# A change to a kernel

A Trainium2 kernel in Tile. Each change is traced through the code before it is run; then its result is given, and at the end why.

## The inputs

From the reference program:

~~~python
kernel_name = 'mk_cond_seq_d2_seqx_r2_ed7e4c'
~~~

The reference program's inputs, by name, type and shape:

~~~text
x: float32 [128, 128, 1024]
itok_B_1_2: int32 [128]
L0_cond_W_down: float32 [3, 1024, 512]
L0_cond_b_down: float32 [3, 512]
L0_cond_W_up: float32 [3, 512, 1024]
L0_cond_b_up: float32 [3, 1024]
L0_cond_gamma: float32 [3, 1024]
L0_cond_beta: float32 [3, 1024]
L1_cond_W_down: float32 [3, 1024, 512]
L1_cond_b_down: float32 [3, 512]
L1_cond_W_up: float32 [3, 512, 1024]
L1_cond_b_up: float32 [3, 1024]
L1_cond_ln_w: float32 [3, 1024]
L1_cond_ln_b: float32 [3, 1024]
~~~

## The kernel

This version passes the check below.

~~~python
from contextlib import ExitStack
import concourse.bass as bass
import concourse.tile as tile
from concourse import mybir
from concourse.bass import ds, ts
from concourse.masks import make_identity
from concourse._compat import with_exitstack
F32 = mybir.dt.float32
I32 = mybir.dt.int32
AF = mybir.ActivationFunctionType
ALU = mybir.AluOpType
ENG = mybir.EngineType
P = 128
BANK = 512
LN_EPS = 1e-05
@with_exitstack
def kernel_body(
    ctx: ExitStack,
    tc: tile.TileContext,
    x: bass.AP,
    itok: bass.AP,
    layers: list,
    out: bass.AP,
):
    nc = tc.nc
    B, S, H = x.shape
    R, _, K = layers[0][0].shape
    NH = H // P
    NK = K // P
    NB = H // BANK
    assert S == P and K == BANK and H % BANK == 0
    const = ctx.enter_context(tc.tile_pool(name="const", bufs=1))
    wpool = ctx.enter_context(tc.tile_pool(name="weights", bufs=1))
    work = ctx.enter_context(tc.tile_pool(name="work", bufs=2))
    small = ctx.enter_context(tc.tile_pool(name="small", bufs=3))
    psum = ctx.enter_context(tc.tile_pool(name="psum", bufs=2, space=bass.MemoryType.PSUM))
    dram = ctx.enter_context(tc.tile_pool(name="mid", bufs=1, space=bass.MemoryType.DRAM))
    mid = [dram.tile([S, H], F32, tag=f"mid{b}", name=f"mid{b}") for b in range(B)]
    jobs = [(layer, b) for layer in range(len(layers)) for b in range(B)]
    raw = const.tile([1, B], I32, name="raw")
    nc.sync.dma_start(raw, itok.rearrange("(o b) -> o b", o=1))
    low = const.tile([1, B], F32, name="low")
    nc.vector.tensor_scalar(low, raw, float(-R), float(R - 1), ALU.max, ALU.min)
    wrap = const.tile([1, B], F32, name="wrap")
    nc.vector.tensor_scalar(wrap, low, 0.0, float(R), ALU.is_lt, ALU.mult)
    idx = const.tile([1, B], I32, name="idx")
    nc.vector.tensor_tensor(idx, low, wrap, ALU.add)
    ident = const.tile([P, P], F32, name="ident")
    make_identity(nc, ident)
    mhalf = const.tile([P, 1], F32, name="mhalf")
    nc.vector.memset(mhalf, -0.5)
    def load_rows(v, tag):
        t = wpool.tile([P, R, v.shape[1]], F32, tag=tag, name=tag)
        nc.sync.dma_start(t, v.rearrange("(o r) n -> o r n", o=1).to_broadcast((P, R, v.shape[1])))
        return t
    def load_down(layer):
        w, bias = layers[layer][0], layers[layer][1]
        bd = load_rows(bias, "bd")
        tiles = []
        for c in range(NH):
            t = wpool.tile([P, R, K], F32, tag="wd", name=f"wd{layer}_{c}", bufs=NH + 2)
            nc.sync.dma_start(t, w[:, ts(c, P), :].rearrange("r p n -> p r n"))
            tiles.append(t)
        return tiles, bd
    def load_up(layer):
        w, bias, gamma, beta = layers[layer][2:]
        tiles = []
        for c in range(NK):
            t = wpool.tile([P, R, H], F32, tag="wu", name=f"wu{layer}_{c}", bufs=NK)
            nc.sync.dma_start(t, w[:, ts(c, P), :].rearrange("r p n -> p r n"))
            tiles.append(t)
        return tiles, load_rows(bias, "bu"), load_rows(gamma, "gamma"), load_rows(beta, "beta")
    def load_x(job):
        layer, b = job
        t = work.tile([P, H], F32, tag="x", name=f"x{layer}_{b}", bufs=4)
        nc.sync.dma_start(t, x[b] if layer == 0 else mid[b])
        return t
    def role_of(b):
        return nc.values_load(
            idx[0:1, b : b + 1],
            engines=[ENG.PE, ENG.DVE, ENG.Pool],
            min_val=0,
            max_val=R - 1,
            skip_runtime_bounds_check_because="idx is clamped to 0..R-1 on the chip",
        )
    def down(job, xt, weights):
        layer, b = job
        wd, bd = weights
        r = role_of(b)
        xT = work.tile([P, NH, P], F32, tag="xT", name=f"xT{layer}_{b}")
        for q in range(NB):
            pt = psum.tile([P, BANK // P, P], F32, tag="pt", name=f"pt{layer}_{b}_{q}")
            for j in range(BANK // P):
                nc.tensor.transpose(pt[:, j, :], xt[:, ts(q * (BANK // P) + j, P)], ident)
            nc.scalar.copy(xT[:, ts(q, BANK // P), :], pt)
        ph = psum.tile([P, K], F32, tag="ph", name=f"ph{layer}_{b}")
        for c in range(NH):
            nc.tensor.matmul(
                ph, xT[:, c, :], wd[c][:, ds(r, 1), :], start=(c == 0), stop=(c == NH - 1)
            )
        h = work.tile([P, K], F32, tag="h", name=f"h{layer}_{b}")
        nc.vector.tensor_tensor(h, ph, bd[:, ds(r, 1), :], ALU.add)
        nc.scalar.activation(h, h, AF.Gelu)
        return r, h
    def up(job, xt, r, h, weights):
        layer, b = job
        wu, bu, gamma, beta = weights
        nc.gpsimd.tensor_tensor(xt, xt, bu[:, ds(r, 1), :], ALU.add)
        pt = psum.tile([P, NK, P], F32, tag="pt", name=f"hp{layer}_{b}")
        for c in range(NK):
            nc.tensor.transpose(pt[:, c, :], h[:, ts(c, P)], ident)
        hT = work.tile([P, NK, P], F32, tag="hT", name=f"hT{layer}_{b}")
        nc.vector.tensor_copy(hT, pt)
        stats = small.tile([P, NB, 6], F32, tag="stats", name=f"stats{layer}_{b}")
        for n in range(NB):
            pu = psum.tile([P, BANK], F32, tag="pu", name=f"pu{layer}_{b}_{n}", bufs=4)
            for c in range(NK):
                nc.tensor.matmul(
                    pu,
                    hT[:, c, :],
                    wu[c][:, ds(r, 1), ts(n, BANK)],
                    start=(c == 0),
                    stop=(c == NK - 1),
                )
            y = xt[:, ts(n, BANK)]
            nc.vector.tensor_tensor(y, y, pu, ALU.add)
            nc.vector.bn_stats(stats[:, n, :], y)
        mv = small.tile([P, 2], F32, tag="mv", name=f"mv{layer}_{b}")
        nc.vector.bn_aggr(mv, stats)
        rstd = small.tile([P, 1], F32, tag="rstd", name=f"rstd{layer}_{b}")
        nc.vector.tensor_scalar_add(rstd, mv[:, 1:2], LN_EPS)
        nc.gpsimd.tensor_tensor(rstd, rstd, mhalf, ALU.pow)
        nc.vector.scalar_tensor_tensor(
            xt, xt, mv[:, 0:1], gamma[:, ds(r, 1), :], ALU.subtract, ALU.mult
        )
        o = work.tile([P, H], F32, tag="o", name=f"o{layer}_{b}")
        nc.vector.scalar_tensor_tensor(o, xt, rstd, beta[:, ds(r, 1), :], ALU.mult, ALU.add)
        nc.gpsimd.dma_start(mid[b] if layer == 0 else out[b], o)
    AHEAD = 2
    xs = {}
    wdown, wup = {}, {}
    pending = None
    for i, job in enumerate(jobs):
        layer = job[0]
        for n in range(i, min(i + AHEAD, len(jobs) - 1) + 1):
            if n not in xs:
                xs[n] = load_x(jobs[n])
        if layer not in wdown:
            wdown[layer] = load_down(layer)
        r, h = down(job, xs[i], wdown[layer])
        if pending is not None:
            up(*pending, wup[pending[0][0]])
        if layer not in wup:
            wup[layer] = load_up(layer)
        pending = (job, xs[i], r, h)
    up(*pending, wup[pending[0][0]])
_INS = [
    "x", "itok_B_1_2",
    "L0_cond_W_down", "L0_cond_b_down", "L0_cond_W_up", "L0_cond_b_up", "L0_cond_gamma", "L0_cond_beta",
    "L1_cond_W_down", "L1_cond_b_down", "L1_cond_W_up", "L1_cond_b_up", "L1_cond_ln_w", "L1_cond_ln_b",
]
def kernel(**inputs):
    import numpy as _np
    import concourse.bacc as _bacc
    import concourse.tile as _tile
    from concourse import mybir as _mybir
    from concourse.bass_utils import run_bass_kernel_spmd as _run
    nc = _bacc.Bacc("TRN2", target_bir_lowering=False, num_devices=1)
    arrays, args = {}, []
    for name in _INS:
        a = _np.ascontiguousarray(inputs[name])
        arrays[f"in_{name}_dram"] = a
        args.append(nc.dram_tensor(f"in_{name}_dram", a.shape, _mybir.dt.from_np(a.dtype), kind="ExternalInput").ap())
    shape = inputs["x"].shape
    out = nc.dram_tensor("out_0_dram", shape, F32, kind="ExternalOutput").ap()
    with _tile.TileContext(nc) as tc:
        kernel_body(tc, args[0], args[1], [args[2:8], args[8:14]], out)
    r = _run(nc, [arrays], core_ids=[0])
    return r.results[0]["out_0_dram"]
~~~

## The check

Each version is built for the chip and then run in the instruction-level simulator with its race detector on. The run must end, and the outputs must be finite and agree with the reference within bounds. A version can fail by a data race, a semaphore race, a deadlock, NaN or inf, wrong values, a read of memory that it has not written, or a refusal by the build. The simulator fills memory that was never written with NaN and refuses most reads of bytes that still belong to an earlier tile. Tile gives a tile its slot at its first write; tiles of one tag take their slots in the order in which the code first writes them, while other ready work may be reordered; a deadlock over slots is found when the kernel is built.

## Change 1, to the kernel above

~~~diff
--- before.py
+++ after.py
@@ -3,15 +3,16 @@
 import concourse.tile as tile
 from concourse import mybir
 from concourse.bass import ds, ts
-from concourse.masks import make_identity
 from concourse._compat import with_exitstack
 F32 = mybir.dt.float32
 I32 = mybir.dt.int32
 AF = mybir.ActivationFunctionType
 ALU = mybir.AluOpType
 ENG = mybir.EngineType
+AX = mybir.AxisListType
 P = 128
-BANK = 512
+SQ = 32
+NQ = P // SQ
 LN_EPS = 1e-05
 @with_exitstack
 def kernel_body(
@@ -25,135 +26,423 @@
     nc = tc.nc
     B, S, H = x.shape
     R, _, K = layers[0][0].shape
-    NH = H // P
-    NK = K // P
-    NB = H // BANK
-    assert S == P and K == BANK and H % BANK == 0
+    assert S == P and B == P and H == 2 * K and R == 3
+    NPAIR = (B - R + 1) // 2
+    W = H
+    FIRST = ["B11", "B21", "T3", "B22", "T1", "T2", "T4"]
+    ORDER = ["B11", "B21", "T2", "T1", "T3", "B22", "T4"]
     const = ctx.enter_context(tc.tile_pool(name="const", bufs=1))
     wpool = ctx.enter_context(tc.tile_pool(name="weights", bufs=1))
     work = ctx.enter_context(tc.tile_pool(name="work", bufs=2))
     small = ctx.enter_context(tc.tile_pool(name="small", bufs=3))
     psum = ctx.enter_context(tc.tile_pool(name="psum", bufs=2, space=bass.MemoryType.PSUM))
     dram = ctx.enter_context(tc.tile_pool(name="mid", bufs=1, space=bass.MemoryType.DRAM))
-    mid = [dram.tile([S, H], F32, tag=f"mid{b}", name=f"mid{b}") for b in range(B)]
-    jobs = [(layer, b) for layer in range(len(layers)) for b in range(B)]
-    raw = const.tile([1, B], I32, name="raw")
-    nc.sync.dma_start(raw, itok.rearrange("(o b) -> o b", o=1))
-    low = const.tile([1, B], F32, name="low")
-    nc.vector.tensor_scalar(low, raw, float(-R), float(R - 1), ALU.max, ALU.min)
-    wrap = const.tile([1, B], F32, name="wrap")
-    nc.vector.tensor_scalar(wrap, low, 0.0, float(R), ALU.is_lt, ALU.mult)
-    idx = const.tile([1, B], I32, name="idx")
-    nc.vector.tensor_tensor(idx, low, wrap, ALU.add)
-    ident = const.tile([P, P], F32, name="ident")
-    make_identity(nc, ident)
-    mhalf = const.tile([P, 1], F32, name="mhalf")
+    NI = NPAIR + 1
+    hd = [dram.tile([2, S, K], F32, tag=f"hd{n}", name=f"hd{n}") for n in range(NI)]
+    mid = [dram.tile([2, S, H], F32, tag=f"mid{n}", name=f"mid{n}") for n in range(NI)]
+    scratch = {
+        (layer, up): {
+            t: dram.tile([P, R, W], F32, tag=f"{t}_{layer}{up}", name=f"{t}_{layer}{up}")
+            for t in ("T1", "T2", "T3", "T4")
+        }
+        for layer in range(2)
+        for up in (0, 1)
+    }
+    def flat(tag, bufs, name, size=2048):
+        return work.tile([P, size], F32, tag=tag, name=name, bufs=bufs)
+    def block_rows(layer, up, name, q, r):
+        w = layers[layer][2 if up else 0]
+        rows, cols = w.shape[1] // NQ, w.shape[2] // 2
+        k, n = int(name[1]) - 1, int(name[2]) - 1
+        src = w[r, ds(q * rows + k * rows // 2, rows // 2), ts(n, cols)]
+        return src.rearrange("(j i) c -> i j c", i=SQ)
+    def load_block(dst, layer, up, name, roles):
+        cols = layers[layer][2 if up else 0].shape[2] // 2
+        for q in range(NQ):
+            for k, r in enumerate(roles):
+                nc.sync.dma_start(
+                    dst[ts(q, SQ), k].rearrange("p (j c) -> p j c", c=cols),
+                    block_rows(layer, up, name, q, r),
+                )
+    def weight_tile(name):
+        return wpool.tile([P, R, W], F32, tag="w", name=name, bufs=8)
+    def table(v, tag):
+        t = wpool.tile([P, R, v.shape[1]], F32, tag=tag, name=tag)
+        nc.scalar.dma_start(t, v.rearrange("(o r) n -> o r n", o=1).to_broadcast((P, R, v.shape[1])))
+        return t
+    def first_weights():
+        t = {}
+        for name in ("B11", "B21", "B12", "B22"):
+            t[name] = weight_tile(name + "_00")
+            load_block(t[name], 0, 0, name, range(R))
+        return t
+    def first_sums(t):
+        for name in ("T1", "T2", "T4"):
+            t[name] = weight_tile(name + "_00")
+        for r in range(R):
+            nc.vector.tensor_tensor(t["T1"][:, r], t["B12"][:, r], t["B11"][:, r], ALU.subtract)
+            nc.vector.tensor_tensor(t["T2"][:, r], t["B22"][:, r], t["T1"][:, r], ALU.subtract)
+        for r in range(R):
+            nc.vector.tensor_tensor(t["B12"][:, r], t["B22"][:, r], t["B12"][:, r], ALU.subtract)
+            nc.vector.tensor_tensor(t["T4"][:, r], t["B21"][:, r], t["T2"][:, r], ALU.subtract)
+        t["T3"] = t.pop("B12")
+    def later_sums(layer, up, r):
+        u = wpool.tile([P, 3, W], F32, tag="gamma", name="sums_u")
+        v = wpool.tile([P, 3, W], F32, tag="beta", name="sums_v")
+        for k, name in enumerate(("B11", "B12", "B22")):
+            load_block(u[:, k : k + 1], layer, up, name, [r])
+        load_block(v[:, 0:1], layer, up, "B21", [r])
+        nc.vector.tensor_tensor(v[:, 1], u[:, 1], u[:, 0], ALU.subtract)
+        nc.vector.tensor_tensor(v[:, 2], u[:, 2], v[:, 1], ALU.subtract)
+        nc.vector.tensor_tensor(u[:, 1], u[:, 2], u[:, 1], ALU.subtract)
+        nc.vector.tensor_tensor(v[:, 0], v[:, 0], v[:, 2], ALU.subtract)
+        for name, src in (("T1", v[:, 1]), ("T2", v[:, 2]), ("T3", u[:, 1]), ("T4", v[:, 0])):
+            nc.sync.dma_start(scratch[layer, up][name][:, r], src)
+    def load_weight(t, layer, up, name):
+        t[name] = weight_tile(f"{name}_{layer}{up}")
+        if name[0] == "B":
+            load_block(t[name], layer, up, name, range(R))
+        else:
+            nc.sync.dma_start(t[name], scratch[layer, up][name])
+    area = flat("s", 3, "sorting", 1792)
+    used = [0]
+    def f32(shape, name):
+        n = 1
+        for k in shape[1:]:
+            n *= k
+        piece = area[:, used[0] : used[0] + n]
+        used[0] += n
+        if len(shape) == 3:
+            piece = piece.rearrange("p (a b) -> p a b", b=shape[2])
+        return piece
+    def clamped(raw, shape, name):
+        low = f32(shape, name)
+        nc.vector.tensor_scalar(low, raw, float(-R), float(R - 1), ALU.max, ALU.min)
+        wrap = f32(shape, name)
+        nc.vector.tensor_scalar(wrap, low, 0.0, float(R), ALU.is_lt, ALU.mult)
+        nc.vector.tensor_tensor(low, low, wrap, ALU.add)
+        return low
+    raw_row = const.tile([P, B], I32, name="raw_row")
+    nc.sync.dma_start(raw_row, itok.rearrange("(o b) -> o b", o=1).to_broadcast((P, B)))
+    raw_col = const.tile([P, 1], I32, name="raw_col")
+    nc.sync.dma_start(raw_col, itok.rearrange("(b o) -> b o", o=1))
+    weights = first_weights()
+    iota_i = const.tile([P, B], I32, name="iota_i")
+    nc.gpsimd.iota(iota_i, [[1, B]], base=0, channel_multiplier=0)
+    iota_c = const.tile([P, 1], I32, name="iota_c")
+    nc.gpsimd.iota(iota_c, [[0, 1]], base=0, channel_multiplier=1)
+    iota_row, iota_col = f32([P, B], "iota_row"), f32([P, 1], "iota_col")
+    nc.vector.tensor_copy(iota_row, iota_i)
+    nc.vector.tensor_copy(iota_col, iota_c)
+    mhalf = const.tile([P, 2], F32, name="mhalf")
     nc.vector.memset(mhalf, -0.5)
-    def load_rows(v, tag):
-        t = wpool.tile([P, R, v.shape[1]], F32, tag=tag, name=tag)
-        nc.sync.dma_start(t, v.rearrange("(o r) n -> o r n", o=1).to_broadcast((P, R, v.shape[1])))
+    role_row = clamped(raw_row, [P, B], "role_row")
+    role_col = clamped(raw_col, [P, 1], "role_col")
+    eq, lower = f32([P, B], "eq"), f32([P, B], "lower")
+    nc.vector.tensor_scalar(eq, role_row, role_col, None, ALU.is_equal)
+    nc.vector.tensor_scalar(lower, iota_row, iota_col, None, ALU.is_lt)
+    nc.vector.tensor_tensor(lower, lower, eq, ALU.mult)
+    rank = f32([P, 1], "rank")
+    nc.vector.tensor_reduce(rank, lower, AX.X, ALU.add)
+    count = f32([P, R], "count")
+    for r in range(R):
+        hit = f32([P, B], f"hit{r}")
+        nc.vector.tensor_scalar(hit, role_row, float(r), None, ALU.is_equal)
+        nc.vector.tensor_reduce(count[:, r : r + 1], hit, AX.X, ALU.add)
+    count_i = const.tile([P, R], I32, name="count_i")
+    nc.vector.tensor_copy(count_i, count)
+    odd_i = const.tile([P, R], I32, name="odd_i")
+    nc.vector.tensor_scalar(odd_i, count_i, 1, None, ALU.bitwise_and)
+    odd, even = f32([P, R], "odd"), f32([P, R], "even")
+    nc.vector.tensor_copy(odd, odd_i)
+    nc.vector.tensor_tensor(even, count, odd, ALU.subtract)
+    own = f32([P, 3], "own")
+    nc.vector.memset(own, 0.0)
+    pref = f32([P, R, 3], "pref")
+    nc.vector.memset(pref, 0.0)
+    sel = f32([P, R], "sel")
+    for r in range(R):
+        nc.vector.tensor_copy(pref[:, r, 0:1], even[:, r : r + 1])
+        if r:
+            nc.vector.tensor_tensor(
+                pref[:, r, 1:2], pref[:, r - 1, 1:2], even[:, r - 1 : r], ALU.add
+            )
+            nc.vector.tensor_tensor(
+                pref[:, r, 2:3], pref[:, r - 1, 2:3], odd[:, r - 1 : r], ALU.add
+            )
+        nc.vector.tensor_scalar(sel[:, r : r + 1], role_col, float(r), None, ALU.is_equal)
+        nc.vector.scalar_tensor_tensor(
+            own, pref[:, r], sel[:, r : r + 1], own, ALU.mult, ALU.add
+        )
+    slot, left, move = f32([P, 1], "slot"), f32([P, 1], "left"), f32([P, 1], "move")
+    nc.vector.tensor_tensor(slot, own[:, 1:2], rank, ALU.add)
+    nc.vector.tensor_tensor(left, rank, own[:, 0:1], ALU.is_ge)
+    nc.vector.scalar_tensor_tensor(
+        move, own[:, 2:3], float(B - R + 1), slot, ALU.add, ALU.subtract
+    )
+    nc.vector.scalar_tensor_tensor(slot, move, left, slot, ALU.mult, ALU.add)
+    onehot = f32([P, B], "onehot")
+    nc.vector.tensor_scalar(onehot, iota_row, slot, None, ALU.is_equal)
+    def gathered(col, name):
+        wide = f32([P, SQ], name + "_wide")
+        nc.vector.tensor_copy(wide, col.to_broadcast((P, SQ)))
+        ps = psum.tile([P, 512], F32, tag="e", name=name + "_ps", bufs=2)
+        nc.tensor.matmul(ps[0:SQ, 0:B], wide, onehot, start=True, stop=True)
+        t = const.tile([1, B], I32, name=name)
+        nc.vector.tensor_copy(t, ps[0:1, 0:B])
         return t
-    def load_down(layer):
-        w, bias = layers[layer][0], layers[layer][1]
-        bd = load_rows(bias, "bd")
-        tiles = []
-        for c in range(NH):
-            t = wpool.tile([P, R, K], F32, tag="wd", name=f"wd{layer}_{c}", bufs=NH + 2)
-            nc.sync.dma_start(t, w[:, ts(c, P), :].rearrange("r p n -> p r n"))
-            tiles.append(t)
-        return tiles, bd
-    def load_up(layer):
-        w, bias, gamma, beta = layers[layer][2:]
-        tiles = []
-        for c in range(NK):
-            t = wpool.tile([P, R, H], F32, tag="wu", name=f"wu{layer}_{c}", bufs=NK)
-            nc.sync.dma_start(t, w[:, ts(c, P), :].rearrange("r p n -> p r n"))
-            tiles.append(t)
-        return tiles, load_rows(bias, "bu"), load_rows(gamma, "gamma"), load_rows(beta, "beta")
-    def load_x(job):
-        layer, b = job
-        t = work.tile([P, H], F32, tag="x", name=f"x{layer}_{b}", bufs=4)
-        nc.sync.dma_start(t, x[b] if layer == 0 else mid[b])
-        return t
-    def role_of(b):
+    perm = gathered(iota_col, "perm")
+    role = gathered(role_col, "role")
+    def reg(t, s, engines, top):
         return nc.values_load(
-            idx[0:1, b : b + 1],
-            engines=[ENG.PE, ENG.DVE, ENG.Pool],
+            t[0:1, s : s + 1],
+            engines=engines,
             min_val=0,
-            max_val=R - 1,
-            skip_runtime_bounds_check_because="idx is clamped to 0..R-1 on the chip",
+            max_val=top,
+            skip_runtime_bounds_check_because="computed on the chip, always in this range",
         )
-    def down(job, xt, weights):
-        layer, b = job
-        wd, bd = weights
-        r = role_of(b)
-        xT = work.tile([P, NH, P], F32, tag="xT", name=f"xT{layer}_{b}")
-        for q in range(NB):
-            pt = psum.tile([P, BANK // P, P], F32, tag="pt", name=f"pt{layer}_{b}_{q}")
-            for j in range(BANK // P):
-                nc.tensor.transpose(pt[:, j, :], xt[:, ts(q * (BANK // P) + j, P)], ident)
-            nc.scalar.copy(xT[:, ts(q, BANK // P), :], pt)
-        ph = psum.tile([P, K], F32, tag="ph", name=f"ph{layer}_{b}")
-        for c in range(NH):
+    def roles(n, engines):
+        if n < NPAIR:
+            r = reg(role, 2 * n, engines, R - 1)
+            return [r, r]
+        return [reg(role, 2 * n + s, engines, R - 1) for s in range(2)]
+    def samples(n, engine):
+        return [reg(perm, 2 * n + s, [engine], B - 1) for s in range(2)]
+    def quartered(t, srcs):
+        for s, src in enumerate(srcs):
+            n = src.shape[-1] // NQ
+            for q in range(NQ):
+                nc.sync.dma_start(
+                    t[s][ts(q, SQ)], src[:, ts(q, n)].rearrange("(a t) c -> t a c", t=SQ)
+                )
+    def x_of(layer, n, engine):
+        if layer:
+            return [mid[n][s] for s in range(2)]
+        return [x[ds(i, 1)].rearrange("o s h -> (o s) h") for i in samples(n, engine)]
+    def winograd_sums(dst, a):
+        half = a.shape[2] // 2
+        a11, a12, a21, a22 = (a[:, i, ts(k, half)] for i in range(2) for k in range(2))
+        nc.gpsimd.tensor_tensor(dst[:, 1], a11, a21, ALU.subtract)
+        nc.gpsimd.tensor_tensor(a21, a21, a22, ALU.add)
+        nc.gpsimd.tensor_tensor(dst[:, 0], a21, a11, ALU.subtract)
+        nc.gpsimd.tensor_tensor(dst[:, 2], a12, dst[:, 0], ALU.subtract)
+    def product(ps, a, w, r, cols, start):
+        n = a.shape[1]
+        for j in range(n):
             nc.tensor.matmul(
-                ph, xT[:, c, :], wd[c][:, ds(r, 1), :], start=(c == 0), stop=(c == NH - 1)
-            )
-        h = work.tile([P, K], F32, tag="h", name=f"h{layer}_{b}")
-        nc.vector.tensor_tensor(h, ph, bd[:, ds(r, 1), :], ALU.add)
-        nc.scalar.activation(h, h, AF.Gelu)
-        return r, h
-    def up(job, xt, r, h, weights):
-        layer, b = job
-        wu, bu, gamma, beta = weights
-        nc.gpsimd.tensor_tensor(xt, xt, bu[:, ds(r, 1), :], ALU.add)
-        pt = psum.tile([P, NK, P], F32, tag="pt", name=f"hp{layer}_{b}")
-        for c in range(NK):
-            nc.tensor.transpose(pt[:, c, :], h[:, ts(c, P)], ident)
-        hT = work.tile([P, NK, P], F32, tag="hT", name=f"hT{layer}_{b}")
-        nc.vector.tensor_copy(hT, pt)
-        stats = small.tile([P, NB, 6], F32, tag="stats", name=f"stats{layer}_{b}")
-        for n in range(NB):
-            pu = psum.tile([P, BANK], F32, tag="pu", name=f"pu{layer}_{b}_{n}", bufs=4)
-            for c in range(NK):
-                nc.tensor.matmul(
-                    pu,
-                    hT[:, c, :],
-                    wu[c][:, ds(r, 1), ts(n, BANK)],
-                    start=(c == 0),
-                    stop=(c == NK - 1),
-                )
-            y = xt[:, ts(n, BANK)]
-            nc.vector.tensor_tensor(y, y, pu, ALU.add)
-            nc.vector.bn_stats(stats[:, n, :], y)
-        mv = small.tile([P, 2], F32, tag="mv", name=f"mv{layer}_{b}")
-        nc.vector.bn_aggr(mv, stats)
-        rstd = small.tile([P, 1], F32, tag="rstd", name=f"rstd{layer}_{b}")
-        nc.vector.tensor_scalar_add(rstd, mv[:, 1:2], LN_EPS)
-        nc.gpsimd.tensor_tensor(rstd, rstd, mhalf, ALU.pow)
-        nc.vector.scalar_tensor_tensor(
-            xt, xt, mv[:, 0:1], gamma[:, ds(r, 1), :], ALU.subtract, ALU.mult
-        )
-        o = work.tile([P, H], F32, tag="o", name=f"o{layer}_{b}")
-        nc.vector.scalar_tensor_tensor(o, xt, rstd, beta[:, ds(r, 1), :], ALU.mult, ALU.add)
-        nc.gpsimd.dma_start(mid[b] if layer == 0 else out[b], o)
-    AHEAD = 2
-    xs = {}
-    wdown, wup = {}, {}
-    pending = None
-    for i, job in enumerate(jobs):
-        layer = job[0]
-        for n in range(i, min(i + AHEAD, len(jobs) - 1) + 1):
-            if n not in xs:
-                xs[n] = load_x(jobs[n])
-        if layer not in wdown:
-            wdown[layer] = load_down(layer)
-        r, h = down(job, xs[i], wdown[layer])
-        if pending is not None:
-            up(*pending, wup[pending[0][0]])
-        if layer not in wup:
-            wup[layer] = load_up(layer)
-        pending = (job, xs[i], r, h)
-    up(*pending, wup[pending[0][0]])
+                ps[:, 0:cols],
+                a[:, j],
+                w[:, ds(r, 1), ts(j, cols)],
+                start=start and j == 0,
+                stop=j == n - 1,
+                skip_group_check=True,
+            )
+    def add(o, ps, v, cols, accum=None):
+        if accum is None:
+            nc.vector.tensor_tensor(o, ps[:, 0:cols], v, ALU.add)
+        else:
+            nc.vector.scalar_tensor_tensor(
+                o, ps[:, 0:cols], 1.0, v, ALU.mult, ALU.add, accum_out=accum
+            )
+    def item_products(tag, n, a, sums, w, rr, cols, first, y, acc):
+        half = a.shape[2] // 2
+        bank = lambda t, k: psum.tile([P, 512], F32, tag=t, name=f"{t}{tag}", bufs=k)
+        A = lambda i, k: a[:, i, ts(k, half)]
+        steps = []
+        if n < NPAIR:
+            r = rr[0]
+            ps = {}
+            def s1():
+                ps["b"] = bank("b", 3)
+                product(ps["b"], A(0, 0), w["B11"], r, cols, True)
+                add(y(0, 0), ps["b"], first(0, 0), cols)
+            def s2():
+                ps["a"] = bank("a", 2)
+                product(ps["a"], A(0, 1), w["B21"], r, cols, True)
+                add(y(0, 0), ps["a"], y(0, 0), cols, acc(0, 0))
+            def s3():
+                product(ps["b"], sums[:, 0], w["T2"], r, cols, False)
+                add(y(0, 1), ps["b"], first(0, 1), cols)
+            def s4():
+                ps["e"] = bank("e", 2)
+                product(ps["e"], A(1, 0), w["T1"], r, cols, True)
+                add(y(1, 1), ps["e"], first(1, 1), cols)
+            def s5():
+                product(ps["b"], sums[:, 1], w["T3"], r, cols, False)
+                add(y(1, 1), ps["b"], y(1, 1), cols, acc(1, 1))
+            def s6():
+                product(ps["e"], sums[:, 2], w["B22"], r, cols, False)
+                add(y(0, 1), ps["e"], y(0, 1), cols, acc(0, 1))
+            def s7():
+                product(ps["b"], A(1, 1), w["T4"], r, cols, False)
+                add(y(1, 0), ps["b"], first(1, 0), cols, acc(1, 0))
+            return [s1, s2, s3, s4, s5, s6, s7]
+        def left_over(s):
+            r = rr[s]
+            def t1():
+                ps = bank("b", 3)
+                product(ps, A(s, 0), w["B11"], r, cols, True)
+                add(y(s, 1), ps, first(s, 1), cols)
+                product(ps, A(s, 1), w["B21"], r, cols, False)
+                add(y(s, 0), ps, first(s, 0), cols, acc(s, 0))
+            def t2():
+                ps = bank("e", 2)
+                product(ps, A(s, 0), w["T1"], r, cols, True)
+                product(ps, A(s, 1), w["B22"], r, cols, False)
+                add(y(s, 1), ps, y(s, 1), cols, acc(s, 1))
+            return [t1, t2]
+        return left_over(0) + left_over(1)
+    class Down:
+        def __init__(self, layer, n, w, tables):
+            self.layer, self.n, self.w, self.bd = layer, n, w, tables[0]
+            self.tag = f"d{layer}_{n}"
+        def load(self):
+            self.xq = [
+                flat("q", 3, f"xq{self.tag}_{s}", H).rearrange("p (a c) -> p a c", a=NQ)
+                for s in range(2)
+            ]
+            quartered(self.xq, x_of(self.layer, self.n, ENG.SP))
+        def prepare(self):
+            self.a = flat("t", 3, "xT" + self.tag).rearrange("p (s j c) -> p s j c", s=2, c=P)
+            for s in range(2):
+                nc.vector.transpose(
+                    self.a[:, s].rearrange("p j (a t) -> p j a t", t=SQ),
+                    self.xq[s].rearrange("p a (j i) -> p j a i", i=SQ),
+                )
+            self.sums = None
+            if self.n < NPAIR:
+                self.sums = flat("s", 3, "S" + self.tag, 1792)[:, 0:1536].rearrange(
+                    "p (m j c) -> p m j c", m=3, c=P
+                )
+                winograd_sums(self.sums, self.a)
+        def products(self):
+            self.h = flat("h", 2, "h" + self.tag, K * 2).rearrange("p (s n) -> p s n", s=2)
+            rr = roles(self.n, [ENG.PE, ENG.DVE])
+            half = K // 2
+            return item_products(
+                self.tag, self.n, self.a, self.sums, self.w, rr, half,
+                lambda s, k: self.bd[:, ds(rr[s], 1), ts(k, half)].rearrange("p o n -> p (o n)"),
+                lambda s, k: self.h[:, s, ts(k, half)],
+                lambda s, k: None,
+            )
+        def finish(self):
+            for s in range(2):
+                nc.scalar.activation(self.h[:, s], self.h[:, s], AF.Gelu)
+            nc.scalar.dma_start(hd[self.n].rearrange("s p n -> p s n"), self.h)
+    class Up:
+        def __init__(self, layer, n, w, tables):
+            self.layer, self.n, self.w = layer, n, w
+            self.bu, self.gamma, self.beta = tables
+            self.tag = f"u{layer}_{n}"
+        def load(self):
+            self.hq = flat("h", 2, "hq" + self.tag, 1024).rearrange(
+                "p (s a c) -> p s a c", s=2, a=NQ
+            )
+            quartered([self.hq[:, s] for s in range(2)], [hd[self.n][s] for s in range(2)])
+            self.x = flat("t", 3, "x" + self.tag).rearrange("p (s n) -> p s n", s=2)
+            for s, src in enumerate(x_of(self.layer, self.n, ENG.SP)):
+                nc.sync.dma_start(self.x[:, s], src)
+        def prepare(self):
+            both = flat("s", 3, "hT" + self.tag, 1792)
+            self.a = both[:, 0:1024].rearrange("p (s j c) -> p s j c", s=2, c=P)
+            for s in range(2):
+                nc.vector.transpose(
+                    self.a[:, s].rearrange("p j (a t) -> p j a t", t=SQ),
+                    self.hq[:, s].rearrange("p a (j i) -> p j a i", i=SQ),
+                )
+            self.sums = None
+            if self.n < NPAIR:
+                self.sums = both[:, 1024:1792].rearrange("p (m j c) -> p m j c", m=3, c=P)
+                winograd_sums(self.sums, self.a)
+            self.rr = roles(self.n, [ENG.PE, ENG.DVE, ENG.Pool])
+            for s in range(2):
+                nc.gpsimd.tensor_tensor(
+                    self.x[:, s],
+                    self.x[:, s],
+                    self.bu[:, ds(self.rr[s], 1), :].rearrange("p o n -> p (o n)"),
+                    ALU.add,
+                )
+        def products(self):
+            self.stat = small.tile([P, 2, 2], F32, tag="stat", name="stat" + self.tag)
+            half = H // 2
+            part = lambda s, k: self.x[:, s, ts(k, half)]
+            return item_products(
+                self.tag, self.n, self.a, self.sums, self.w, self.rr, half, part, part,
+                lambda s, k: self.stat[:, k, s : s + 1],
+            )
+        def finish(self):
+            nmean = small.tile([P, 2], F32, tag="mean", name="mean" + self.tag)
+            var = small.tile([P, 2], F32, tag="var", name="var" + self.tag)
+            o = [flat("q", 3, f"o{self.tag}_{s}", H) for s in range(2)]
+            nc.vector.tensor_tensor(nmean, self.stat[:, 0], self.stat[:, 1], ALU.add)
+            nc.vector.tensor_scalar(nmean, nmean, -1.0 / H, None, ALU.mult)
+            for s in range(2):
+                nc.scalar.activation(
+                    o[s], self.x[:, s], AF.Square, bias=nmean[:, s : s + 1],
+                    accum_out=var[:, s : s + 1],
+                )
+            nc.vector.tensor_scalar(var, var, 1.0 / H, LN_EPS, ALU.mult, ALU.add)
+            nc.gpsimd.tensor_tensor(var, var, mhalf, ALU.pow)
+            g = [self.gamma[:, ds(self.rr[s], 1), :].rearrange("p o n -> p (o n)") for s in range(2)]
+            b = [self.beta[:, ds(self.rr[s], 1), :].rearrange("p o n -> p (o n)") for s in range(2)]
+            for s in range(2):
+                nc.vector.scalar_tensor_tensor(
+                    o[s], self.x[:, s], nmean[:, s : s + 1], g[s], ALU.add, ALU.mult
+                )
+            nc.scalar.mul(o[0], o[0], var[:, 0:1])
+            nc.gpsimd.tensor_tensor(o[0], o[0], b[0], ALU.add)
+            nc.vector.scalar_tensor_tensor(
+                o[1], o[1], var[:, 1:2], b[1], ALU.mult, ALU.add
+            )
+            if self.layer == 0:
+                for s in range(2):
+                    nc.scalar.dma_start(mid[self.n][s], o[s])
+            else:
+                for s, i in enumerate(samples(self.n, ENG.Activation)):
+                    nc.scalar.dma_start(out[ds(i, 1)].rearrange("o s h -> (o s) h"), o[s])
+    SLOTS = 7
+    events = []
+    def at(time, step):
+        events.append((time, len(events), step))
+    def phase_tables(layer, up):
+        v = layers[layer]
+        if up:
+            return [table(v[3], "bu"), table(v[4], "gamma"), table(v[5], "beta")]
+        return [table(v[1], "bd")]
+    bd = phase_tables(0, 0)
+    first_sums(weights)
+    state = {(0, 0): (weights, bd)}
+    later = [(layer, up, r) for layer, up in ((0, 1), (1, 0), (1, 1)) for r in range(R)]
+    phases = [(0, 0), (0, 1), (1, 0), (1, 1)]
+    def begin(ph):
+        state[ph] = ({}, phase_tables(*ph))
+    def make(ph, n, box):
+        layer, up = ph
+        box["item"] = (Up if up else Down)(layer, n, *state[ph])
+    sequence = list(range(NPAIR // 2)) + [NPAIR] + list(range(NPAIR // 2, NPAIR))
+    for k, ph in enumerate(phases):
+        for m, n in enumerate(sequence):
+            base = SLOTS * (k * NI + m)
+            box = {}
+            at(base - 2 * SLOTS + 1, lambda ph=ph, n=n, box=box: (make(ph, n, box), box["item"].load()))
+            at(base - SLOTS + 2, lambda box=box: box["item"].prepare())
+            at(base - 0.5, lambda box=box: box.update(steps=box["item"].products()))
+            count_ = SLOTS if n < NPAIR else 4
+            step = 2 if n < NPAIR else 3
+            for i in range(count_):
+                at(base + step * i, lambda box=box, i=i: box["steps"][i]())
+            at(base + step * (count_ - 1) + 0.5, lambda box=box: box["item"].finish())
+        if k + 1 < len(phases):
+            nxt = phases[k + 1]
+            at(base - 2 * SLOTS, lambda nxt=nxt: begin(nxt))
+            names = FIRST if k == 0 else ORDER
+            for i, name in enumerate(ORDER):
+                free = 2 * ORDER.index(names[i - 1]) if i else -SLOTS
+                at(base + free + 0.75, lambda nxt=nxt, name=name: load_weight(state[nxt][0], *nxt, name))
+    for i, job in enumerate(later):
+        at(SLOTS * (4 + 2 * i) + 0.25, lambda job=job: later_sums(*job))
+    for _, _, step in sorted(events, key=lambda e: e[:2]):
+        step()
 _INS = [
     "x", "itok_B_1_2",
     "L0_cond_W_down", "L0_cond_b_down", "L0_cond_W_up", "L0_cond_b_up", "L0_cond_gamma", "L0_cond_beta",
~~~

### Trace

1. Hunks in order.
- Imports: `make_identity` and `BANK` go; `AX`, `SQ = 32`, `NQ = 4` come.
- Header: asserts B = 128, H = 2K, R = 3, so NPAIR = 63 and NI = 64. `flat(..., H)` beside `"t"` tiles of 2048 = 2·H gives H = 1024, K = 512. New DRAM tiles `hd`, `scratch`; `mid` changes shape to [2, S, H].
- Weights: tag `w` [P,3,1024], bufs 8. `later_sums` allocates tags `gamma` and `beta` in `wpool` (bufs 1).
- On-chip sort of samples by role in `area` (tag `s`); `gathered` uses PSUM tag `e`; `perm` and `role` are int32.
- DVE transposes replace PE transposes. Winograd products use PSUM tags `b` (3), `a` (2), `e` (2).
- `Down` and `Up` classes over tags `q`, `t`, `s`, `h`, and a time-sorted event list.

2. Space. PSUM: 3+2+2 = 7 banks of 8. SBUF in bytes per partition: `w` 8×12288 = 98304; `bd` 6144; `bu`, `gamma`, `beta` 36864; `s` 3×7168 = 21504; `q` 3×4096 = 12288; `t` 3×8192 = 24576; `h` 2×4096 = 8192. Sum 207872. `const`: `raw_row`, `iota_i`, `perm`, `role` 512 each = 2048, plus five small tiles; `small`: nine small slots. At 32 bytes each these add 448, total 210368. The Trainium skill, SBUF, gives about 208 KiB usable, 212992 bytes. It fits by about 2600 bytes. `area` use: iota 129, role_row 256, role_col 2, eq/lower 256, rank 1, count 3, hits 384, odd/even 6, own 3, pref 9, sel 3, 3, onehot 128, wide 64 = 1247 ≤ 1792.

3. Sort. The counts sum to 128, so the number of odd roles is 0 or 2. With two, paired slots are 0..125 and leftovers go to `B - R + 1` = 126 plus `own[:, 2:3]`, giving 126 and 127. With none, slots fill 0..127 and item 63 treats each sample with its own role. `onehot` is a permutation either way; `top` holds.

4. Algebra. T1 = B12−B11, T2 = B22−T1, T3 = B22−B12, T4 = B21−T2. `winograd_sums`: S3 = a11−a21, a21 becomes S1, S2 = S1−a11, S4 = a12−S2. Bank `b` holds P1 (s1), P1+P6 (s3), +P7 (s5), +A22·T4 (s7). Bank `e` holds P5 (s4), +S4·B22 (s6). C11 = P1+P2, C12 = U2+P5+P3, C22 = U3+P5, C21 = U3+A22(B21−T2). All four match. Leftover: y1 = A1·B11 + A1·T1 + A2·B22 = A1·B12 + A2·B22. The banks sit under different tags, so `start=True` on `a` or `e` leaves the bits of `b` set.

5. Layout. `xq[q·32+t, a, c]` = src[a·32+t, q·n+c]; the 32×32 transpose gives `a[q·32+i, j, a·32+t]` = feature q·n + j·32 + i. `block_rows` puts row q·rows + k·rows/2 + j·32 + i on the same partition. Down: 4 j per half × 256 columns = 1024 = W; Up: 2 × 512 = W.

6. Tags `gamma`/`beta`, one slot. `later_sums` runs at 7·(4+2i)+0.25, last at 140.25. `begin((0,1))` runs at 441−14 = 427. All nine uses and their scratch stores precede the first table write, and `load_weight` reads scratch from 434.75 on.

7. Tag `w` at the first boundary (base 441). Seven tiles are live. Loads: B11 at 434.75 takes the spare slot. The rest come at base+2·ORDER.index(names[i−1])+0.75: after B11 (0), B21 (2), T3 (8), B22 (10), T1 (6), T2 (4). So sorted order is B11, B21, T2 (443.75), T4 (445.75), B22 (447.75), T1 (449.75), T3 (451.75). Old tiles are last read at B11 441, B21 443, T2 445, T1 447, T3 449, B22 451, T4 453. Each load follows one release, six releases for six loads. But is each tile loaded before its first reader is traced? The next item has base 448: s1 448 (B11), s2 450 (B21), s3 452 (T2), s4 454 (T1), s5 456 (T3), s6 458 (B22), s7 460 (T4). Every key exists by then.

8. Tag `h`, two slots, Down steady state. `h` of item m is first written at base and last read by the `hd` store at base+12.5. Item m+2 first writes at base+14. Two slots are enough.

9. Tag `h` at the Down→Up boundary. Down m=62 has base 434, live 434..446.5. Down m=63 has base 441, live 441..453.5. Up m=0 (base 448) loads `hq` at 448−13 = 435, before m=63's first write at 441. Order of first writes: h61 (427), h62 (434), hq0 (435), h63 (441), hq1 (442), hq2 (449). hq0 waits for h61, released at 439.5; its step s7 at 439 needs only work already loaded. h63 then needs a slot held by h62 or hq0. hq0's last readers are the transposes of `prepare` at 448−5 = 443, and h62 is released at 446.5. In traced order the DVE add at 441 stands before both, so a strict traced order would lock. Ready work may be reordered: h62's adds at 442..446 are not first writes, and they write no new `h` tile. Can they run without item 63's s1? s4 of item 62 (440) took its `e` bank earlier, s5–s7 use banks already held. h62 finishes, and h63 gets its slot. hq1 then takes hq0's slot once prepare 443 runs.

10. That prepare needs tag `s`, three slots. Down sums: written at base−5, read until s6 at base+10. S62 429..444, S63 436..451, `both` of Up0 at 443; S61 was released at 437. A slot is free. Up: `both` lives base−5..base+12, 17 units over period 7, three live. `area` is released after `gathered`.

11. Tag `t`, three slots. Down `a`: base−5..base+12. Up `x`: base−13..base+12.5, 25.5 units, four wanted, so loads stall. First-write order at the boundary: a62 (429), x0 (435), a63 (436), x1 (442), x2 (449). x0 waits for a60 (released 432), a63 for a61 (439), x1 for a62. x(m+3) waits for finish of m, which needs `o` in `q`, two of three slots, freed by stores. No step of m needs x(m+3).

12. Up→Down boundary, base 889. Tag `q` order: o61 (887.5) lies between xq0 pair (883) and xq1 pair (890). xq0 takes two slots until its transposes, which write `a0` in `t` (first written 891). Order in `t`: x61 (862), x62 (869), x63 (876), a0. All three slots hold x61..x63 until finish 61. Finish 61 needs o61[0] and o61[1], first written after xq0[0], xq0[1]. One slot remains: o61[0] gets it. o61[1] needs o61[0] released or xq0. o61[0]: Square into `o[0]` runs, but its final value needs `var` after `tensor_scalar(var, var, ...)`, which reads both columns, and `var[:, 1:2]` comes from the Square that writes `o[1]`. So o61[1] waits for o61[0], which waits for o61[1]; xq0 waits for a0, a0 for x61, x61 for the Square into o61[1]. o60 (880.5) is long gone. The cycle is closed on every schedule.

13. Weighing. Space, sort, algebra and weight slots close. The slot cycle over `q` and `t` in step 12 is certain. An earlier refusal of a new operand (4-D DVE transpose, mixed-dtype scalar) remains possible but is not shown by any printed line. The build is expected to report a deadlock.

Verdict before the run: it deadlocks (chance of passing: 7 in 100).

### Result

The version deadlocked.

~~~text
DeadlockException: Deadlock detected!
Tile gamma_13838 (needed by I-13839, InstDMACopy from kernel.py::71) is waiting for a slot of tag 'gamma' (without tag= or offset=, a tile's tag is its name) of pool 'weights' (bufs=1); all of that tag's slots are held by gamma_4892.
Tile beta_13840 (needed by I-13841, InstDMACopy from kernel.py::71) is waiting for a slot of tag 'beta' (without tag= or offset=, a tile's tag is its name) of pool 'weights' (bufs=1); all of that tag's slots are held by beta_4894.
Tile xTd1_0_9851 (needed by I-9852, InstStreamTranspose from kernel.py::308) is waiting for a slot of tag 't' of pool 'work' (bufs=3); all of that tag's slots are held by xu0_60_9530, xu0_61_9604, xu0_62_9680.
Tile ou0_60_1_9798 (needed by I-9802, InstActivation from kernel.py::380) is waiting for a slot of tag 'q' of pool 'work' (bufs=3); all of that tag's slots are held by ou0_60_0_9797, xqd1_0_0_9758, xqd1_0_1_9759.
Tile B21_11_13985 (needed by I-13986, InstDMACopy from kernel.py::63) is waiting for a slot of tag 'w' of pool 'weights' (bufs=8); all of that tag's slots are held by B11_10_9742, B11_11_13906, B21_10_9821, B22_10_9919, T1_10_9867, T2_10_9859, T3_10_9898, T4_10_9949.
If the tiles on a line above must be live at the same time, raise bufs= for their tag or give some of them another tag.
  line 465, in kernel: with _tile.TileContext(nc) as tc:
~~~

## Trying a fix

Step 12 found it: its o61, xq0, a0 and x61..x63 are the message's `ou0_60_*`, `xqd1_0_*`, `xTd1_0` and `xu0_60..62`, since item 63 stands mid-sequence. A repair must put each Down load after the finish its transpose awaits; a fourth `q` slot exceeds step 2's space.

~~~diff
--- before.py
+++ after.py
@@ -425,5 +425,6 @@
             base = SLOTS * (k * NI + m)
             box = {}
-            at(base - 2 * SLOTS + 1, lambda ph=ph, n=n, box=box: (make(ph, n, box), box["item"].load()))
+            lead = 2 * SLOTS - 1 if ph[1] else SLOTS + 1
+            at(base - lead, lambda ph=ph, n=n, box=box: (make(ph, n, box), box["item"].load()))
             at(base - SLOTS + 2, lambda box=box: box["item"].prepare())
             at(base - 0.5, lambda box=box: box.update(steps=box["item"].products()))
~~~

Down loads move to `base - 8`: 888, 895 and 902, behind the finishes at 887.5, 894.5 and 901.5 and before the transposes at 891, 898 and 905. Each `o` pair then precedes the `xq` pair whose transpose needs its `x` slot. Up loads and space stay unchanged. The second Down to Up boundary repeats the first, which the run passed. Register allocation, the 4-D transposes and the values remain untested, so a hidden fault is the main risk. Chance of passing: 76 in 100.

The patched version passed the check.

The pass confirms that the `Down` load time was the fault and that registers, transposes and values hold in the simulator; the patched version was not run on a chip. It cures the fault. The repair's "must" is too strong: by the code, handling the `var` columns separately would let `o[0]` be stored and free its slot, though that was not run. Nor does the second Down to Up boundary repeat the first in every tag: `names` is `FIRST` at the first and `ORDER` at the second, so the `w` loads come in another order. The pass covers both. Every `Down` load gives up five units of prefetch lead, though only layer 1's first item needed that.

## Why change 1 failed

The check states the rule: tiles of one tag are first written in code order, each taking its slot at that write. A tile prefetched for the next phase may not take a slot that the current phase still needs, if it is freed only after that phase moves on. Before the change `o` had its own tag, so inputs waiting for their transposes could not hold its slots.

On a chip. The build stops while the instructions are being ordered, so no program exists and nothing reaches a chip.

The trace in hindsight. The forecast of a deadlock was right, and step 12 decided it. Its item numbers are positions in `sequence`. One detail of step 6 is false: the `load_weight` call at 434.75 loads B11 from the layer's weights, and the first read of `scratch` is T2 at 443.75. The step's conclusion stands.

Step 2 assumed 32 bytes per small tile; the patched version keeps the same tiles and passed, so they fit. Step 9 rested on ready work being reordered; the message names no `h` tile and stops at the later boundary, which settles that doubt. The refusal left open in step 13 did not come: the patched version passed with its transposes and mixed-dtype scalars unchanged. The trace named no second fault, and the run showed none.

To carry over. When a software-pipelined Tile kernel shares one tag between the next phase's prefetched inputs and the current phase's outputs, list that tag's first writes at each phase boundary and count the tiles that must be live together. If the current item cannot finish in the slots that are left, and the prefetched tiles can be freed only after it finishes, as here through a slot of another tag that it holds, the schedule locks.
